# A change to a kernel

A Trainium2 kernel in Tile for eight cores. Each change is traced through the code before it is run; then its result is given, and at the end why.

## The inputs

From the reference program:

~~~python
kernel_name = 'mk_seq_preln_d1_jaxref_r4_c3c013'
~~~

The reference program's inputs, by name, type and shape, before any split over the cores:

~~~text
L0_attn_x: bfloat16 [4, 2048, 512]
L0_attn_time_maa_k: bfloat16 [1, 1, 512]
L0_attn_time_maa_v: bfloat16 [1, 1, 512]
L0_attn_time_maa_r: bfloat16 [1, 1, 512]
L0_attn_time_maa_g: bfloat16 [1, 1, 512]
L0_attn_time_decay: bfloat16 [32, 1]
L0_attn_time_faaaa: bfloat16 [32, 1]
L0_attn_Wr: bfloat16 [512, 512]
L0_attn_Wk: bfloat16 [512, 512]
L0_attn_Wv: bfloat16 [512, 512]
L0_attn_Wg: bfloat16 [512, 512]
L0_attn_Wo: bfloat16 [512, 512]
L0_attn_gamma: bfloat16 [512]
L0_attn_beta: bfloat16 [512]
L0_ffn_W0: bfloat16 [2048, 512]
L0_ffn_bias0: bfloat16 [2048]
L0_ffn_W1: bfloat16 [512, 2048]
L0_ffn_bias1: bfloat16 [512]
~~~

## The kernel

This version passes the check below.

~~~python
from concourse import mybir, bass
BF = mybir.dt.bfloat16
F32 = mybir.dt.float32
I32 = mybir.dt.int32
ALU = mybir.AluOpType
ACT = mybir.ActivationFunctionType
AX = mybir.AxisListType
P = 128
C = 512
NB = 4
NT = 8
H = 32
NF = 16
EPS_LN = 1e-5
EPS_GN = 1e-5 * 144
def input_shard_spec():
    return {}
def kernel(tc, ins, outs):
    nc = tc.nc
    ins = {k: v[tuple(slice(None) for _ in v.shape)] for k, v in ins.items()}
    outs = [o[tuple(slice(None) for _ in o.shape)] for o in outs]
    out = outs[0]
    V, S, G, PE = nc.vector, nc.scalar, nc.gpsimd, nc.tensor
    from contextlib import ExitStack
    with ExitStack() as es:
        sb = es.enter_context(tc.sbuf_pool(name="sb", bufs=1))
        wk = es.enter_context(tc.sbuf_pool(name="wk", bufs=2))
        ps = es.enter_context(tc.psum_pool(name="ps", bufs=1))
        dr = es.enter_context(tc.tile_pool(name="dr", bufs=1, space=bass.MemoryType.DRAM))
        es.enter_context(tc.manual_schedule(engines={mybir.EngineType.Pool}))
        es_early = ExitStack()
        ea = es_early.enter_context(tc.sbuf_pool(name="ea", bufs=1))
        tpb = ps.tile([P, 512], F32, name="tpb")
        half = [0]
        def pmm(name, tag="mm", dt=F32):
            if tag == "tp":
                half[0] ^= 1
                t = tpb[:, 256 * half[0]:256 * half[0] + 256]
                return t if dt == F32 else t.bitcast(dt)
            n = 512 * (1 if dt == F32 else 2)
            return ps.tile([P, n], dt, name=name, tag=tag, bufs={"mm": 3, "sc": 2, "y": 2}[tag])
        def x4(name):
            return ea.tile([P, NB, 512], BF, name=name, tag="x4", bufs=4)
        pid_s = nc.sync.partition_id()
        xf = ins["L0_attn_x"].flatten_outer_dims()
        x = sb.tile([P, NT, C], BF, name="x")
        xh = ea.tile([1, C], BF, name="xh")
        for a, z in ((0, 2), (2, 4), (4, 6), (6, 8)):
            src = xf[bass.ds(pid_s * 1024 + a * P, (z - a) * P), :].rearrange("(t p) c -> p t c", p=P)
            nc.sync.dma_start(x[:, a:z, :], src)
            if a == 0:
                nc.sync.dma_start(xh[:], xf[bass.ds((pid_s * 1024 + 8191) % 8192, 1), :])
        def wT_load(pool, name, nb_out, nb_in):
            t = pool.tile([P, nb_in, nb_out * P], BF, name="wT_" + name)
            nc.sync.dma_start_transpose(t[:], ins[name])
            return t
        td = ins["L0_attn_time_decay"].flatten()
        tdm = ea.tile([8, NB], BF, name="tdm")
        nc.gpsimd.dma_start(tdm[:], td.rearrange("(b h) -> h b", h=8))
        tdu = ea.tile([P, 2, H], BF, name="tdu")
        nc.gpsimd.dma_start(tdu[:, 0, :], td.partition_broadcast(P))
        nc.gpsimd.dma_start(tdu[:, 1, :], ins["L0_attn_time_faaaa"].flatten().partition_broadcast(P))
        vr = ea.tile([16, P], BF, name="vr")
        vr2 = ea.tile([24, P], BF, name="vr2")
        for i, n in enumerate(["time_maa_k", "time_maa_v", "time_maa_r", "time_maa_g"]):
            nc.scalar.dma_start(vr[4 * i:4 * i + 4, :], ins["L0_attn_" + n].flatten().rearrange("(b p) -> b p", p=P))
        wv_nat = x4("wv_nat")
        nc.scalar.dma_start(wv_nat[:], ins["L0_attn_Wv"].rearrange("(o p) c -> p o c", p=P))
        wkT = wT_load(ea, "L0_attn_Wk", 4, 4)
        wrT = wT_load(ea, "L0_attn_Wr", 4, 4)
        wgT = wT_load(ea, "L0_attn_Wg", 4, 4)
        woT = wT_load(sb, "L0_attn_Wo", 4, 4)
        w0T = wT_load(sb, "L0_ffn_W0", NF, 4)
        w1T = wT_load(sb, "L0_ffn_W1", 4, NF)
        first = ExitStack()
        first.enter_context(tc.manual_schedule(engines={mybir.EngineType.PE, mybir.EngineType.Activation, mybir.EngineType.DVE}))
        warm = sb.tile([P, 256], BF, name="warm")
        V.memset(warm[:], 0.5)
        ident = sb.tile([P, P], BF, name="ident")
        V.memset(ident[:], 1.0)
        blk = sb.tile([P, 8, 16], BF, name="blk")
        V.memset(blk[:], 1.0)
        sel = ea.tile([8, P], BF, name="sel")
        V.memset(sel[:], 1.0)
        It = ea.tile([P, 64], BF, name="It")
        V.memset(It[:], 1.0)
        alt = ea.tile([P, 4, 2], F32, name="alt")
        V.memset(alt[:, :, 0:1], 0.0)
        V.memset(alt[:, :, 1:2], 1.0)
        G.affine_select(out=ident[:], in_=ident[:], pattern=[[1, P]], compare_op=ALU.is_equal, fill=0.0, base=0, channel_multiplier=-1)
        G.affine_select(out=blk[:], in_=blk[:], pattern=[[-16, 8], [0, 16]], compare_op=ALU.is_ge, fill=0.0, base=0, channel_multiplier=1)
        G.affine_select(out=blk[:], in_=blk[:], pattern=[[16, 8], [0, 16]], compare_op=ALU.is_ge, fill=0.0, base=15, channel_multiplier=-1)
        G.affine_select(out=sel[:], in_=sel[:], pattern=[[1, P]], compare_op=ALU.is_ge, fill=0.0, base=0, channel_multiplier=-16)
        G.affine_select(out=sel[:], in_=sel[:], pattern=[[-1, P]], compare_op=ALU.is_ge, fill=0.0, base=15, channel_multiplier=16)
        pid_v = nc.vector.partition_id()
        hm = sb.tile([P, 1], F32, name="hm")
        V.tensor_copy(hm[:], alt[:].rearrange("p a b -> p (a b)")[:, bass.ds(pid_v, 1)])
        hmb = ea.tile([1, 1], BF, name="hmb")
        V.tensor_copy(hmb[:], hm[0:1, :])
        cen = ea.tile([P, P], BF, name="cen")
        V.scalar_tensor_tensor(cen[:], blk[:].rearrange("p a b -> p (a b)"), -1.0 / 16, ident[:], ALU.mult, ALU.add)
        par = sb.tile([P, 2], F32, name="par")
        V.tensor_reduce(par[:], blk[:, :, 0:1].rearrange("p (g two) o -> p two (g o)", two=2), AX.X, ALU.add)
        e63 = ea.tile([P, 1], F32, name="e63")
        c64 = ea.tile([P, 17], F32, name="c64")
        ci = ea.tile([P, 64], F32, name="ci")
        Et = ea.tile([P, 64], F32, name="Et")
        for q in range(2):
            r = slice(64 * q, 64 * q + 64)
            G.iota(e63[r, :], [[0, 1]], base=63, channel_multiplier=-1, allow_small_or_imprecise_dtypes=True)
            G.iota(Et[r, :], [[1, 64]], base=-1, channel_multiplier=-1, allow_small_or_imprecise_dtypes=True)
            G.affine_select(out=It[r, :], in_=It[r, :], pattern=[[1, 64]], compare_op=ALU.is_equal, fill=0.0, base=0, channel_multiplier=-1)
        for q in range(2):
            r = slice(64 * q, 64 * q + 64)
            G.affine_select(out=Et[r, :], in_=Et[r, :], pattern=[[1, 64]], compare_op=ALU.is_gt, fill=1e34, base=0, channel_multiplier=-1)
        G.iota(c64[:], [[64, 17]], base=0, channel_multiplier=0, allow_small_or_imprecise_dtypes=True)
        G.iota(ci[:], [[1, 64]], base=0, channel_multiplier=0, allow_small_or_imprecise_dtypes=True)
        v = sb.tile([P, NT, C], BF, name="v")
        nc.gpsimd.dma_start(vr2[0:4, :], ins["L0_attn_gamma"].rearrange("(b p) -> b p", p=P))
        nc.gpsimd.dma_start(vr2[4:8, :], ins["L0_attn_beta"].rearrange("(b p) -> b p", p=P))
        nc.gpsimd.dma_start(vr2[8:24, :], ins["L0_ffn_bias0"].rearrange("(b p) -> b p", p=P))
        b1bc = sb.tile([P, C], BF, name="b1bc")
        nc.gpsimd.dma_start(b1bc[:], ins["L0_ffn_bias1"].partition_broadcast(P))
        def rsqrt_steps(o, var, n, scale, eps, tag):
            v = wk.tile([P, n], F32, name="rs_v" + tag, bufs=2)
            b = wk.tile([P, n], F32, name="rs_b" + tag, bufs=2)
            y = wk.tile([P, n], F32, name="rs_y" + tag, bufs=2)
            y2 = wk.tile([P, n], F32, name="rs_z" + tag, bufs=2)
            yield V.tensor_scalar(v[:], var, 0.5 * scale, 0.5 * eps, ALU.mult, ALU.add)
            yield V.tensor_scalar(y[:].bitcast(I32), v[:].bitcast(I32), -0.5, 1597463007.0 - 4194304.0, ALU.mult, ALU.add)
            for src, dst in ((y[:], y2[:]), (y2[:], o)):
                if n == 1:
                    yield V.tensor_scalar(b[:], src, src, v[:], ALU.mult, ALU.mult)
                    yield V.tensor_scalar(dst, b[:], 1.5, src, ALU.subtract, ALU.mult)
                else:
                    yield V.tensor_tensor(b[:], src, src, ALU.mult)
                    yield V.tensor_tensor(b[:], b[:], v[:], ALU.mult)
                    yield V.scalar_tensor_tensor(dst, b[:], 1.5, src, ALU.subtract, ALU.mult)
        def weave(steps, work):
            work = list(work)
            for _ in steps:
                if work:
                    work.pop(0)()
            for fn in work:
                fn()
        lwrow = ea.tile([P, H], F32, name="lwrow")
        lwP = ea.tile([P, NB], F32, name="lwP")
        kwt = ea.tile([P, H, 16], BF, name="kwt")
        w64 = sb.tile([P, 17, NB], F32, name="w64")
        rwt = sb.tile([P, NB, 64], BF, name="rwt")
        vec = sb.tile([P, 40], F32, name="vec")
        def w64_table():
            for b in range(NB):
                S.activation(w64[:, :, b], c64[:], ACT.Exp, scale=lwP[:, b:b + 1])
        def rw_table():
            for b in range(NB):
                S.activation(rwt[:, b, :], ci[:], ACT.Exp, scale=lwP[:, b:b + 1])
        def late_vectors():
            vt2 = pmm("vt2", "tp", BF)
            PE.transpose(vt2[:, 0:24], vr2[:], ident[0:24, 0:24])
            V.tensor_copy(vec[:, 16:40], vt2[:, 0:24])
        def maa(i, b):
            return vec[:, 4 * i + b:4 * i + b + 1]
        wvT = ea.tile([P, NB, C], BF, name="wvT")
        def wv_centre(b):
            t = pmm("wvp")
            for o in range(4):
                PE.matmul(t[:, o * P:(o + 1) * P], wv_nat[:, o, b * P:(b + 1) * P], cen[:], start=True, stop=True)
            S.copy(wvT[:, b, :], t[:])
        O = 8
        xT = ea.tile([P, NB, 1024 + O], BF, name="xT")
        dT = ea.tile([P, NB, 1024], BF, name="dT")
        mv = ea.tile([P, NT + 1, 2], F32, name="mv")
        rst = ea.tile([P, NT + 1], F32, name="rst")
        V.memset(mv[:, 0, :], 1.0)
        xnh = ea.tile([1, C], BF, name="xnh")
        kT = sb.tile([P, NB, 1024], BF, name="kT")
        Sall = ea.tile([P, 17, NB, 32], F32, name="Sall")
        V.memset(Sall[:, 0], 0.0)
        D = sb.tile([P, 4, 8, 64], BF, name="D")
        xkvs, kvs = {}, {}
        dparts = {}
        def decay_a(g):
            lwg = lwrow[:].rearrange("p (b g q) -> p g b q", b=4, g=4, q=2)[:, g]
            da = wk.tile([P, 4, 2, 64], F32, name="da", tag="f2k", bufs=2)
            Eb = Et[:].unsqueeze(1).unsqueeze(1).to_broadcast([P, 4, 2, 64])
            G.tensor_tensor(da[:], lwg.unsqueeze(3).to_broadcast([P, 4, 2, 64]), Eb, ALU.mult)
            dparts["a", g] = da
        def decay_b(g):
            S.activation(D[:, g], dparts["a", g][:].rearrange("p b q i -> p (b q) i"), ACT.Exp)
        def decay_u(g):
            ug = tdu[:, 1, :].rearrange("p (b g q) -> p g b q", b=4, g=4, q=2)[:, g]
            Ib = It[:].unsqueeze(1).unsqueeze(1).to_broadcast([P, 4, 2, 64])
            ud = ea.tile([P, 4, 2, 64], BF, name="ud", bufs=3)
            G.tensor_tensor(ud[:], ug.unsqueeze(3).to_broadcast([P, 4, 2, 64]), Ib, ALU.mult)
            dparts[g] = ud
        def decay_table(g):
            V.tensor_tensor(D[:, g], D[:, g], dparts[g][:].rearrange("p b q i -> p (b q) i"), ALU.add)
        sts = {}
        def stats_a(i):
            sts[i] = wk.tile([P, 6], F32, name="st", bufs=4)
            V.bn_stats(sts[i][:], x[:, i, :])
        def stats_b(i):
            V.bn_aggr(mv[:, 1 + i, :], sts[i][:])
        def stats(i):
            stats_a(i)
            stats_b(i)
        def halo_stats():
            xq = ea.tile([1, C], BF, name="xq")
            sums = ea.tile([1, 3], F32, name="sums")
            S.activation(xq[:], xh[:], ACT.Copy, accum_out=sums[:, 0:1])
            S.activation(sums[:, 1:2], sums[:, 0:1], ACT.Copy, scale=-1.0 / C)
            S.activation(xq[:], xh[:], ACT.Square, bias=sums[:, 1:2], accum_out=sums[:, 2:3])
            S.activation(mv[0:1, 0, 1:2], sums[:, 2:3], ACT.Copy, scale=1.0 / C)
            S.activation(mv[0:1, 0, 0:1], sums[:, 1:2], ACT.Copy, scale=-1.0)
        def inv_std(q0, q1):
            c0 = 2 * q0 + (1 if q0 else 0)
            c1 = 2 * q1 + 3
            return rsqrt_steps(rst[:, c0:c1], mv[:, c0:c1, 1], c1 - c0, 1.0, EPS_LN, "lhmn"[q0])
        tps = {}
        def ln_apply(i):
            xi = ea.tile([P, C], BF, name="xn", bufs=3)
            V.tensor_scalar(xi[:], x[:, i, :], mv[:, 1 + i, 0:1], rst[:, 1 + i:2 + i], ALU.subtract, ALU.mult)
            tps[i] = xi
        def ln_transpose(q):
            tps["t", q] = tp = pmm("xtp", "mm", BF)
            for j, i in enumerate((2 * q, 2 * q + 1)):
                for b in range(NB):
                    PE.transpose(tp[:, b * 256 + j * P:b * 256 + (j + 1) * P], tps[i][:, b * P:(b + 1) * P], ident[:])
        def ln_copy(q):
            S.copy(xT[:, :, O + q * 256:O + (q + 1) * 256], tps["t", q][:].rearrange("p (b t) -> p b t", b=NB))
        def shift_diff(q, E):
            lo, hi = q * 256, (q + 1) * 256
            E.tensor_tensor(dT[:, :, lo:hi], xT[:, :, O + lo - 1:O + hi - 1], xT[:, :, O + lo:O + hi], ALU.subtract)
        def mix_alloc(q):
            xkv = x4("xkv")
            xkvs[q] = xkv[:, :, 0:256], xkv[:, :, 256:512]
        later = []
        def run_later():
            while later:
                later.pop(0)()
        def k_mix(q):
            lo, hi = q * 256, (q + 1) * 256
            xk = xkvs[q][0]
            na = 2 if q == 0 else 4
            def add(a, z):
                V.tensor_tensor(xk[:, a:z], xk[:, a:z], xT[:, a:z, O + lo:O + hi], ALU.add)
            for b in range(na, NB):
                later.append(lambda b=b: S.activation(xk[:, b, :], dT[:, b, lo:hi], ACT.Copy, scale=maa(0, b)))
            mul = [lambda b=b: V.tensor_scalar(xk[:, b, :], dT[:, b, lo:hi], maa(0, b), None, ALU.mult) for b in range(na)]
            if q:
                return mul + [lambda: add(0, 4)]
            run_later()
            return mul + [lambda: add(0, 2), lambda: add(2, 4)]
        def v_mix(q):
            lo, hi = q * 256, (q + 1) * 256
            for b in range(NB):
                S.activation(xkvs[q][1][:, b, :], dT[:, b, lo:hi], ACT.Copy, scale=maa(1, b))
        def v_add(q):
            lo, hi = q * 256, (q + 1) * 256
            xv = xkvs[q][1]
            G.tensor_tensor(xv, xv, xT[:, :, O + lo:O + hi], ALU.add)
        def k_proj(q, m):
            lo, hi = q * 256, (q + 1) * 256
            t = pmm("kp")
            for mm in range(2):
                for b in range(NB):
                    PE.matmul(t[:, mm * 256:mm * 256 + 256], wkT[:, b, (m + mm) * P:(m + mm + 1) * P], xkvs[q][0][:, b, :], start=(b == 0), stop=(b == NB - 1))
            S.copy(kT[:, m:m + 2, lo:hi], t[:].rearrange("p (m t) -> p m t", m=2))
        def v_proj(q, j):
            i = 2 * q + j
            t = pmm("vp", "sc")
            for b in range(NB):
                PE.matmul(t[:], xkvs[q][1][:, b, j * P:(j + 1) * P], wvT[:, b, :], start=(b == 0), stop=(b == NB - 1))
            S.copy(v[:, i, :], t[:])
        def kw_transpose(i):
            kvs["t", i] = tk = pmm("tk", "tp", BF)
            for b in range(NB):
                PE.transpose(tk[:, b * P:(b + 1) * P], kT[:, b, i * P:(i + 1) * P], ident[:])
        def kw_scale(i):
            kw = wk.tile([P, C], BF, name="kw", bufs=3)
            V.tensor_tensor(kw[:], kvs["t", i][:, 0:C], kwt[:].rearrange("p h n -> p (h n)"), ALU.mult)
            kvs[i] = kw
        def kv_outer(q):
            kvs["kv", q] = kv = [pmm("kv", "y") for _ in range(2)]
            for j in range(2):
                i = 2 * q + j
                for p in range(16):
                    b, g = p // 4, p % 4
                    for h in range(2):
                        r = slice(64 * h, 64 * h + 64)
                        PE.matmul(kv[h][32 * g:32 * g + 32, j * 128 + b * 32:j * 128 + b * 32 + 32], kvs[i][r, 32 * p:32 * p + 32],
                                  v[r, i, 32 * p:32 * p + 32], start=True, stop=True, tile_position=(64 * h, 32 * g))
        def state_steps(q):
            for j in range(2):
                for h in range(2):
                    c = 4 * q + 2 * j + h
                    yield V.tensor_tensor(Sall[:, c + 1], Sall[:, c], w64[:, 1, :].unsqueeze(2).to_broadcast([P, NB, 32]), ALU.mult)
                    yield V.tensor_tensor(Sall[:, c + 1], Sall[:, c + 1], kvs["kv", q][h][:, j * 128:(j + 1) * 128].rearrange("p (b c) -> p b c", b=4), ALU.add)
        rT = sb.tile([P, NB, 1024], BF, name="rT")
        gT = sb.tile([P, NB, 1024], BF, name="gT")
        rg = {}
        def r_mix(hf):
            lo, hi = hf * 512, (hf + 1) * 512
            rg[0, hf] = xr = x4("xr")
            if hf == 0:
                mul = [lambda b=b: V.tensor_scalar(xr[:, b, :], dT[:, b, lo:hi], maa(2, b), None, ALU.mult) for b in range(NB)]
            else:
                mul = [lambda b=b: S.activation(xr[:, b, :], dT[:, b, lo:hi], ACT.Copy, scale=maa(2, b)) for b in range(NB)]
            cut = [(G if b < 2 else V, b, b + 1) for b in range(4)] if hf else ((G, 0, 3), (V, 3, 4))
            return mul + [lambda E=E, a=a, z=z: E.tensor_tensor(xr[:, a:z, :], xr[:, a:z, :], xT[:, a:z, O + lo:O + hi], ALU.add) for E, a, z in cut]
        def g_mix(hf):
            lo, hi = hf * 512, (hf + 1) * 512
            rg[1, hf] = xg = x4("xg")
            mul = [lambda b=b: S.activation(xg[:, b, :], dT[:, b, lo:hi], ACT.Copy, scale=maa(3, b)) for b in range(NB)]
            cut = [(G if b < 2 else V, b, b + 1) for b in range(4)] if hf else ((G, 0, 2), (V, 2, 4))
            return mul + [lambda E=E, a=a, z=z: E.tensor_tensor(xg[:, a:z, :], xg[:, a:z, :], xT[:, a:z, O + lo:O + hi], ALU.add) for E, a, z in cut]
        def run(fns):
            for fn in fns:
                fn()
        def rg_proj(k, hf, m):
            w = wgT if k else wrT
            rg["t", k, hf, m] = t = pmm("rgp")
            for b in range(NB):
                PE.matmul(t[:], w[:, b, m * P:(m + 1) * P], rg[k, hf][:, b, :], start=(b == 0), stop=(b == NB - 1))
        def rg_copy(k, hf, m):
            lo, hi = hf * 512, (hf + 1) * 512
            if k:
                S.activation(gT[:, m, lo:hi], rg["t", k, hf, m][:], ACT.Silu)
            else:
                S.copy(rT[:, m, lo:hi], rg["t", k, hf, m][:])
        wps = pmm("wps", "y")
        def warm_up(n):
            for _ in range(n):
                PE.matmul(wps[:, 0:256], warm[:, 0:P], warm[:], start=True, stop=True)
        warm_up(26)
        halo_stats()
        S.activation(lwrow[:], tdu[:, 0, :], ACT.Exp)
        lp = pmm("lp", "tp")
        PE.matmul(lp[:, 0:NB], sel[:], tdm[:], start=True, stop=True)
        S.activation(lwP[:], lp[:, 0:NB], ACT.Exp)
        stats(0)
        stats(1)
        weave(inv_std(0, 0), [lambda: V.tensor_scalar(lwrow[:], lwrow[:], 1e4, 1e-30, ALU.min, ALU.max),
                              lambda: V.tensor_scalar(lwrow[:], lwrow[:], -1.0, None, ALU.mult),
                              lambda: V.tensor_scalar(lwP[:], lwP[:], 1e4, -1.0, ALU.min, ALU.mult)])
        decay_a(0)
        decay_a(1)
        for b in range(3):
            wv_centre(b)
        S.activation(kwt[:], lwrow[:].unsqueeze(2).to_broadcast([P, H, 16]), ACT.Exp, scale=e63[:])
        ln_apply(0)
        ln_apply(1)
        V.tensor_scalar(xnh[:], xh[:], mv[0:1, 0, 0:1], rst[0:1, 0:1], ALU.subtract, ALU.mult)
        ln_transpose(0)
        hp = pmm("hp", "tp")
        for b in range(NB):
            PE.matmul(hp[:, b:b + 1], xnh[0:1, b * P:(b + 1) * P], hmb[0:1, 0:1], start=True, stop=True)
        ln_copy(0)
        wv_centre(3)
        vt = pmm("vt", "tp", BF)
        PE.transpose(vt[:, 0:16], vr[:], ident[0:16, 0:16])
        warm_up(22)
        stats_a(2)
        V.tensor_copy(xT[:, :, O - 1:O], hp[:, 0:NB].unsqueeze(2))
        stats_a(3)
        V.tensor_copy(vec[:, 0:16], vt[:, 0:16])
        mix_alloc(0)
        shift_diff(0, V)
        stats_b(2)
        stats_b(3)
        km = k_mix(0)
        weave(inv_std(1, 1), km)
        v_mix(0)
        v_add(0)
        decay_u(0)
        decay_u(1)
        ln_apply(2)
        ln_apply(3)
        k_proj(0, 0)
        ln_transpose(1)
        ln_copy(1)
        k_proj(0, 2)
        stats(4)
        stats(5)
        mix_alloc(1)
        weave(inv_std(2, 2), [lambda: shift_diff(1, V)] + k_mix(1))
        v_mix(1)
        v_add(1)
        decay_u(2)
        v_proj(0, 0)
        v_proj(0, 1)
        ln_apply(4)
        ln_apply(5)
        stats(6)
        stats(7)
        kw_transpose(0)
        kw_transpose(1)
        kw_scale(0)
        kw_scale(1)
        decay_b(0)
        k_proj(1, 0)
        ln_transpose(2)
        ln_copy(2)
        k_proj(1, 2)
        w64_table()
        mix_alloc(2)
        weave(inv_std(3, 3), [lambda: shift_diff(2, V)] + k_mix(2))
        v_mix(2)
        v_add(2)
        v_proj(1, 0)
        v_proj(1, 1)
        decay_b(1)
        decay_a(2)
        decay_a(3)
        kw_transpose(2)
        kw_transpose(3)
        kv_outer(0)
        weave(state_steps(0), [lambda: ln_apply(6), lambda: ln_apply(7), lambda: kw_scale(2), lambda: kw_scale(3), lambda: decay_table(0)])
        decay_u(3)
        k_proj(2, 0)
        ln_transpose(3)
        ln_copy(3)
        k_proj(2, 2)
        mix_alloc(3)
        run([lambda: shift_diff(3, V)] + k_mix(3))
        v_mix(3)
        v_add(3)
        v_proj(2, 0)
        kv_outer(1)
        v_proj(2, 1)
        decay_b(2)
        decay_b(3)
        kw_transpose(4)
        kw_transpose(5)
        xr0 = r_mix(0)
        weave(state_steps(1), xr0[:2] + [lambda: kw_scale(4), lambda: kw_scale(5)] + xr0[2:])
        k_proj(3, 0)
        k_proj(3, 2)
        xg0 = g_mix(0)
        v_proj(3, 0)
        rw_table()
        kv_outer(2)
        kw_transpose(6)
        kw_transpose(7)
        v_proj(3, 1)
        weave(state_steps(2), [lambda: None, lambda: kw_scale(6), lambda: kw_scale(7)])
        decay_table(1)
        xg0[0]()
        xg0[1]()
        xg0[4]()
        xg0[2]()
        xg0[3]()
        rg_proj(0, 0, 0)
        rg_copy(0, 0, 0)
        kv_outer(3)
        Sx = ea.tile([P, 9, NB * 32], BF, name="Sx")
        Sme = ea.tile([P, NB * 32], BF, name="Sme")
        V.memset(Sx[:, 0], 0.0)
        weave(state_steps(3), [])
        V.tensor_copy(Sme[:], Sall[:, 16].rearrange("p b c -> p (b c)"))
        xg0[5]()
        xg1 = g_mix(1)
        for m in (1, 2, 3):
            rg_proj(0, 0, m)
            rg_copy(0, 0, m)
        tload = ea.tile([P, 2], F32, name="tload")
        S.activation(tload[:, 0:1], par[:, 0:1], ACT.Silu)
        late_vectors()
        with tc.collective(replica_groups=[list(range(8))], shared_outs=[Sx[:]], sems=1) as cc:
            n = cc.remote_dma_broadcast_einops(Sx[:, 1:9, :], Sme[:], remote_sem=cc.sems[0], repeat="R p f -> S p R f")
            cc.wait_inc(cc.sems[0], n, acquire=[Sx[:]])
        Sin = ea.tile([P, NB, 32], F32, name="Sin")
        sc3 = sb.tile([P, 16, NB, 32], BF, name="sc3")
        sc2s = {}
        def take_state():
            marks["Sin"] = name_of(V.tensor_scalar(Sin[:].rearrange("p b c -> p (b c)"), Sx[:].rearrange("p r f -> p (r f)")[:, bass.ds(pid_v * 128, 128)], hm[:], None, ALU.mult))
        def states_a(c, n, E):
            sc2s[c] = sc2 = ea.tile([P, 4, NB, 32], F32, name="sc2", bufs=1)
            E.tensor_tensor(sc2[:, 0:n], w64[:, c:c + n, :].unsqueeze(3).to_broadcast([P, n, NB, 32]),
                            Sin[:].unsqueeze(1).to_broadcast([P, n, NB, 32]), ALU.mult)
        def states_b(c, n, E):
            E.tensor_tensor(sc3[:, c:c + n], sc2s[c][:, 0:n], Sall[:, c:c + n], ALU.add)
        smask = blk[:].rearrange("p a b -> p (a b)").rearrange("p (g c) -> p g c", g=4)
        x1s, zTs = {}, {}
        marks = {}
        NOSYNC = mybir.DependencyInfo(mybir.DependencyClass.NoSync, mybir.DependencyReason.DATA)
        def name_of(inst):
            return (inst.ins if hasattr(inst, "ins") else inst).name
        def hold(inst, mark):
            if mark in marks:
                tc.add_manual_dep(inst.ins if hasattr(inst, "ins") else inst, marks[mark], NOSYNC, reason="earlier tiles first")
        def attn(i, t0, when=None):
            ts = slice(i * P, (i + 1) * P)
            L = {}
            rTi = rT[:, :, ts].rearrange("p b (q i) -> p b q i", q=2)
            out = []
            def at(key, t):
                def put(fn):
                    out.append((when[key] if when and key in when else t0 + t, fn))
                    return fn
                return put
            for s in range(2):
                @at(f"rAB{s}", -2.4 + 0.6 * s)
                def _(s=s):
                    if s == 0:
                        L["rAB"] = wk.tile([P, NB, 2, 2, 64], BF, name="rAB", bufs=2)
                    if i == 0 or i >= 3:
                        m = V.tensor_scalar(L["rAB"][:, :, :, s, :], rTi, par[:, s:s + 1], None, ALU.mult)
                    else:
                        m = S.activation(L["rAB"][:, :, :, s, :], rTi, ACT.Copy, scale=par[:, s:s + 1])
                    if i >= 4:
                        hold(m, "x2_2")
            @at("rw", -6.0)
            def _():
                L["rw"] = wk.tile([P, NB, 2, 64], BF, name="rw", bufs=2)
                m = G.tensor_tensor(L["rw"][:], rTi, rwt[:].unsqueeze(2).to_broadcast([P, NB, 2, 64]), ALU.mult)
            for gs, t in (((0, 1), 0.0), ((2, 3), 0.8)):
                @at(f"sc{gs[0]}", t)
                def _(gs=gs):
                    for g in gs:
                        L["t", g] = pmm("scp", "sc" if i or gs[0] == 0 else "y")
                    for b in range(NB):
                        for g in gs:
                            for q in range(2):
                                c = 2 * i + q
                                PE.matmul(L["t", g][64 * q:64 * q + 64, b * 128:(b + 1) * 128], kT[32 * g:32 * g + 32, b, c * 64:c * 64 + 64],
                                          L["rAB"][32 * g:32 * g + 32, b, q].rearrange("p a i -> p (a i)"), start=True, stop=True,
                                          tile_position=(32 * g, 64 * q))
            for g in range(4):
                @at(f"m{g}", 0.6 + 0.6 * g)
                def _(g=g):
                    L[g] = a = wk.tile([P, NB, 2, 64], BF, name="attm", bufs=5)
                    m = V.tensor_tensor(a[:].rearrange("p b q i -> p (b q) i"), L["t", g][:].rearrange("p (h i) -> p h i", i=64), D[:, g], ALU.mult)
                    if i >= 4:
                        hold(m, f"x2_{i - 2}")
            @at("sbd", -5.5)
            def _():
                L["sbd"] = sbd = wk.tile([P, 2, NB, 4, 32], BF, name="sbd", bufs=2)
                (G if i >= 2 else V).tensor_tensor(sbd[:].rearrange("p q b g c -> p (q b) g c"),
                                sc3[:, 2 * i:2 * i + 2].rearrange("p q b c -> p (q b) c").unsqueeze(2).to_broadcast([P, 8, 4, 32]),
                                smask.unsqueeze(1).to_broadcast([P, 8, 4, 32]), ALU.mult)
            for gs, t in (((0, 1), 3.2), ((2, 3), 3.8)):
                @at(f"av{gs[0]}", t)
                def _(gs=gs):
                    if gs[0] == 0:
                        L["yp"] = pmm("yp", "y")
                    for g in gs:
                        for b in range(NB):
                            for s in range(2):
                                h = 8 * b + 2 * g + s
                                for q in range(2):
                                    r = slice(64 * q, 64 * q + 64)
                                    PE.matmul(L["yp"][r, h * 16:h * 16 + 16], L[g][r, b, s, :], v[r, i, h * 16:h * 16 + 16], start=(h == 0), stop=False,
                                              tile_position=(64 * q, 64 * q), skip_group_check=True)
            @at("inter", 4.4)
            def _():
                for b in range(NB):
                    for q in range(2):
                        PE.matmul(L["yp"][64 * q:64 * q + 64, b * P:(b + 1) * P], L["rw"][:, b, q],
                                  L["sbd"][:, q, b].rearrange("p g c -> p (g c)"), start=False, stop=True, tile_position=(0, 64 * q),
                                  skip_group_check=True)
            @at("ysq", 4.9)
            def _():
                L["ysq"] = wk.tile([P, C], F32, name="ysq", tag="f2k", bufs=2)
                S.activation(L["ysq"][:], L["yp"][:], ACT.Square)
            @at("ysb", 5.4)
            def _():
                L["ysb"] = wk.tile([P, C], BF, name="ysb", bufs=2)
                marks[f"ysb{i}"] = name_of(S.copy(L["ysb"][:], L["yp"][:]))
            @at("vs", 5.6)
            def _():
                L["vs"] = wk.tile([P, H], F32, name="vs", bufs=2)
                L["rs"] = wk.tile([P, H], F32, name="rs", bufs=2)
                m = V.tensor_reduce(L["vs"][:], L["ysq"][:].rearrange("p (h n) -> p h n", n=16), AX.X, ALU.add)
                if i >= 4:
                    hold(m, f"x2_{i - 1}")
                L["gn"] = rsqrt_steps(L["rs"][:], L["vs"][:], H, 1.0 / 16, EPS_GN, "g")
            for k in range(8):
                at(f"gn{k}", 6.4 + 0.22 * k)(lambda: next(L["gn"]))
            @at("yn", 8.5)
            def _():
                L["yn"] = yn = wk.tile([P, C], BF, name="yn", bufs=2)
                marks[f"yn{i}"] = name_of(V.tensor_tensor(yn[:].rearrange("p (h n) -> p h n", n=16), L["ysb"][:].rearrange("p (h n) -> p h n", n=16),
                                L["rs"][:].unsqueeze(2).to_broadcast([P, H, 16]), ALU.mult))
            @at("gt", 9.2)
            def _():
                L["ty"] = ty = pmm("ty", "tp", BF)
                for b in range(NB):
                    PE.transpose(ty[:, b * P:(b + 1) * P], L["yn"][:, b * P:(b + 1) * P], ident[:])
            for b in range(NB):
                @at(f"zn{b}", 9.7 + 0.35 * b)
                def _(b=b):
                    if b == 0:
                        L["zn"] = wk.tile([P, NB, P], BF, name="zn", bufs=2)
                    S.activation(L["zn"][:, b, :], L["ty"][:, b * P:(b + 1) * P], ACT.Identity, bias=vec[:, 20 + b:21 + b], scale=vec[:, 16 + b:17 + b])
            zcuts = ((0, 2), (2, 4)) if i in (1, 2) else ((0, 4),)
            for a, e in zcuts:
                @at(f"z{a}", 11.2)
                def _(a=a, e=e):
                    if a == 0:
                        L["z"] = wk.tile([P, NB, P], BF, name="z", bufs=2)
                    V.tensor_tensor(L["z"][:, a:e], L["zn"][:, a:e], gT[:, a:e, ts], ALU.mult)
            @at("op", 11.8)
            def _():
                L["o"] = o = pmm("op", "y")
                for b in range(NB):
                    PE.matmul(o[:], L["z"][:, b, :], woT[:, b, :], start=(b == 0), stop=(b == NB - 1))
            @at("x1", 13.0)
            def _():
                L["x1"] = wk.tile([P, C], BF, name="x1", bufs=2)
                V.tensor_tensor(L["x1"][:], L["o"][:], x[:, i, :], ALU.add)
            @at("st", 13.7)
            def _():
                L["st"] = wk.tile([P, 6], F32, name="st2", bufs=2)
                V.bn_stats(L["st"][:], L["x1"][:])
            @at("mv", 14.4)
            def _():
                L["mv"] = wk.tile([P, 2], F32, name="mv2", bufs=2)
                V.bn_aggr(L["mv"][:], L["st"][:])
                L["rs2"] = wk.tile([P, 1], F32, name="rs2", bufs=2)
                L["ln"] = rsqrt_steps(L["rs2"][:], L["mv"][:, 1:2], 1, 1.0, EPS_LN, "2")
            for k in range(6):
                at(f"ln{k}", 14.6 + 0.22 * k)(lambda: next(L["ln"]))
            @at("x1b", 15.5)
            def _():
                x1s[i] = wk.tile([P, C], BF, name="x1b", bufs=5)
                G.tensor_tensor(x1s[i][:], L["x1"][:], b1bc[:], ALU.add)
            @at("x2", 16.7)
            def _():
                L["x2"] = wk.tile([P, C], BF, name="x2", bufs=2)
                marks[f"x2_{i}"] = name_of(V.tensor_scalar(L["x2"][:], L["x1"][:], L["mv"][:, 0:1], L["rs2"][:], ALU.subtract, ALU.mult))
            @at("tz", 17.2)
            def _():
                zTs[i] = wk.tile([P, NB, P], BF, name="zT", bufs=3)
                L["tz"] = tz = pmm("tz", "tp", BF)
                for b in range(NB):
                    PE.transpose(tz[:, b * P:(b + 1) * P], L["x2"][:, b * P:(b + 1) * P], ident[:])
            @at("zt", 17.6)
            def _():
                marks[f"zt{i}"] = name_of(S.copy(zTs[i][:], L["tz"][:, 0:512].rearrange("p (b t) -> p b t", b=NB)))
            return out
        la, pieces, cc = None, None, None
        of = out.flatten_outer_dims().rearrange("(r t p) c -> r t p c", r=8, t=NT)
        NDR = 2
        HALF = (0, 256), (256, 512)
        cuts = {i: HALF if i >= 6 else ((0, C),) for i in range(NT)}
        parts = [(i, c0, c1) for i in range(NT) for c0, c1 in cuts[i]]
        def send(i, ot, c0, c1):
            k = parts.index((i, c0, c1))
            sem = cc.sems[k]
            n = cc.remote_dma_broadcast_einops(pieces[k][:], ot[:, c0:c1], remote_sem=sem, repeat="R p f -> S R p f" if k < NDR else "R p f -> S p R f")
            cc.wait_inc(sem, n, acquire=[pieces[k][:]])
            nc.sync.dma_start(of[:, i] if k < NDR else of[:, i, :, c0:c1].rearrange("r p c -> p r c"), pieces[k][:])
        def ffn(i):
            L = {}
            def up(f):
                if f == 0:
                    L["h"] = la.tile([P, NF, P], BF, name="hT", bufs=3)
                L["t"] = t = pmm("fp")
                for o in range(2):
                    for b in range(NB):
                        PE.matmul(t[:, o * P:(o + 1) * P], w0T[:, b, (f + o) * P:(f + o + 1) * P], zTs[i][:, b, :], start=(b == 0), stop=(b == NB - 1))
                for o in range(2):
                    S.activation(L["h"][:, f + o, :], t[:, o * P:(o + 1) * P], ACT.Gelu, bias=vec[:, 24 + f + o:25 + f + o])
            def down(f, n, c0, c1):
                if f == 0:
                    L["e", c0] = pmm("ep")
                    if c0 == 0:
                        L["ot"] = la.tile([P, C], BF, name="ot", bufs=4)
                for f in range(f, f + n):
                    PE.matmul(L["e", c0][:, c0:c1], L["h"][:, f, :], w1T[:, f, c0:c1], start=(f == 0), stop=(f == NF - 1))
                if f == NF - 1:
                    V.tensor_tensor(L["ot"][:, c0:c1], L["e", c0][:, c0:c1], x1s[i][:, c0:c1], ALU.add)
                    send(i, L["ot"], c0, c1)
            ups = [lambda f=f: up(f) for f in range(0, NF, 2)]
            n = 2 * len(cuts[i])
            return ups, [lambda f=f, c0=c0, c1=c1: down(f, n, c0, c1) for c0, c1 in cuts[i] for f in range(0, NF, n)]
        units = []
        def spread(work, t0, t1):
            for k, fn in enumerate(work):
                units.append((t0 + (t1 - t0) * k / len(work), fn))
        def chain(key, n, t0, dt=0.22):
            return {f"{key}{k}": t0 + dt * k for k in range(n)}
        first_tiles = [
            dict(rAB0=0.0, rAB1=0.3, sc0=0.6, m0=1.0, m1=1.6, sc2=0.7, m2=2.5, m3=3.1, rw=0.15, av0=3.55, av2=3.56, sbd=5.9, inter=5.95,
                 ysq=7.0, ysb=7.5, vs=7.6, **chain("gn", 8, 8.2, 0.2), yn=9.9, gt=10.0, **chain("zn", 4, 10.01, 0.01), z0=10.5, op=11.01, x1=12.6,
                 st=12.7, mv=13.41, **chain("ln", 6, 14.0, 0.1), x1b=15.3, x2=14.91, tz=15.0, zt=15.1),
            dict(rAB0=0.1, rAB1=0.4, sc0=3.45, m0=6.1, m1=6.6, rw=8.1, sc2=8.05, m2=10.7, m3=11.3, sbd=11.9, av0=11.95, av2=12.1,
                 inter=13.9, ysq=14.05, ysb=14.1, vs=14.35, **chain("gn", 8, 15.0, 0.15), yn=16.5, gt=19.75, **chain("zn", 4, 19.76, 0.01), z0=20.25, z2=20.45, op=23.5,
                 x1=25.2, st=25.9, mv=26.5, **chain("ln", 6, 26.7), x1b=25.5, x2=28.0, tz=28.3, zt=28.4),
            dict(rAB0=10.3, rAB1=10.4, sc0=11.92, m0=12.8, m1=13.4, sc2=13.95, rw=13.0, sbd=14.0, m2=14.95, m3=15.2, av0=18.9, av2=18.95,
                 inter=18.97, ysq=18.98, ysb=18.99, vs=19.0, **chain("gn", 8, 19.1, 0.2), yn=21.5, gt=24.1, **chain("zn", 4, 24.11, 0.01), z0=26.54, z2=26.55, op=26.6,
                 x1=29.4, st=30.1, mv=30.8, **chain("ln", 6, 31.0), x1b=30.0, x2=32.3, tz=32.7, zt=32.8),
            dict(rAB0=25.3, rAB1=25.4, sc0=26.0, m0=28.1, m1=28.2, sc2=28.8, rw=28.0, sbd=28.5, m2=32.4, m3=32.5, av0=33.0, av2=33.1,
                 inter=33.2, ysq=34.0, ysb=34.3, vs=34.5)]
        early = dict(rAB0=-4.8, rAB1=-4.2, sc0=-2.6, m0=-2.0, m1=-1.4, sc2=-1.2, m2=-0.8, m3=-0.2)
        for i, t0 in enumerate([0.0, 0.0, 15.7, 28.3, 38.5, 49.0, 59.5, 70.0]):
            units += attn(i, t0, first_tiles[i] if i < 4 else {key: t0 + t for key, t in early.items()})
        units.append((3.0, take_state))
        for c, n, t, E in ((0, 2, 3.05, V), (2, 2, 5.4, G), (4, 4, 5.9, G), (8, 4, 14.2, G), (12, 4, 16.0, G)):
            units += [(t, lambda c=c, n=n, E=E: states_a(c, n, E)), (t + 0.15, lambda c=c, n=n, E=E: states_b(c, n, E))]
        units += list(zip((0.35, 1.0, 2.0, 2.05, 0.36, 1.01, 7.2, 7.21), xg1))
        units += [(0.31, lambda: decay_table(2)), (0.32, lambda: decay_table(3))]
        xr1 = r_mix(1)
        units += list(zip((7.55, 7.56, 7.9, 7.95, 7.8, 7.92, 9.92, 9.93), xr1))
        for k, hf, ts in ((1, 0, (-0.2, 0.8, 2.3, 5.9)), (1, 1, (7.3, 8.1, 9.0, 11.0)), (0, 1, (10.2, 11.5, 14.0, 14.9))):
            for m, t in enumerate(ts):
                units += [(t, lambda k=k, hf=hf, m=m: rg_proj(k, hf, m)), (min(t + (1.5 if t in (5.9, 11.0) else 1.15), 18.0), lambda k=k, hf=hf, m=m: rg_copy(k, hf, m))]
        units.append((13.0, lambda: S.activation(tload[:, 1:2], par[:, 0:1], ACT.Gelu)))
        ups, downs = zip(*[ffn(i) for i in range(NT)])
        units += list(zip((19.0, 19.7, 20.2, 22.6, 23.4, 24.05, 25.3, 26.5), ups[0]))
        spread(downs[0], 27.4, 33.6)
        spread(ups[1], 28.6, 35.5)
        for i, t0, t1 in ((2, 35.5, 46.0), (3, 46.0, 57.0), (4, 57.0, 68.0), (5, 68.0, 79.0), (6, 79.0, 89.5)):
            spread(ups[i], t0, t1)
            spread(downs[i - 1], t0 - 0.7, (t1 if i < 6 else 84.5) - 0.7)
        spread(downs[6], 90.0, 94.0)
        spread(ups[7], 94.0, 98.0)
        spread(downs[7], 98.0, 102.0)
        units.sort(key=lambda u: u[0])
        cces = ExitStack()
        for t, fn in units:
            if t >= 32.9:
                first.close()
            if la is None and t >= 18.15:
                es_early.close()
                la = es.enter_context(tc.sbuf_pool(name="la", bufs=1))
                pieces = [dr.tile([8, P, C], BF, name=f"piece{i}") if i < NDR else la.tile([P, 8, c1 - c0], BF, name=f"piece{i}")
                          for i, (_, c0, c1) in enumerate(parts)]
                cc = cces.enter_context(tc.collective(replica_groups=[list(range(8))], shared_outs=[p[:] for p in pieces], sems=len(parts)))
            fn()
        cces.close()
~~~

## The check

Each version is built for the chip and then run in the instruction-level simulator with its race detector on. The run must end, and the outputs must be finite and agree with the reference within bounds. A version can fail by a data race, a semaphore race, a deadlock, NaN or inf, wrong values, a read of memory that it has not written, or a refusal by the build. The simulator fills memory that was never written with NaN and refuses most reads of bytes that still belong to an earlier tile. Tile gives a tile its slot at its first write; tiles of one tag take their slots in the order in which the code first writes them, while other ready work may be reordered; a deadlock over slots is found when the kernel is built. The race detector takes semaphore waits and drains, with what follows from them, as order. Queue order serves between TensorE's matmuls and transposes, except in the row-tile case below; on another engine it does not order a compute instruction's write after an earlier compute instruction's read, whatever the distance. It also counts as data races, when nothing orders them, two engines on one PSUM bank and 32-partition quadrant, reads included; two matmuls from different row tiles of one tiling mode into one bank and quadrant; and two Pool instructions in which different Q7 cores both read or both write the same 16 partitions, the cores being counted from each operand's start partition. A wait on an engine's compute instruction covers its earlier compute instructions. Most reads of SBUF or PSUM bytes last written under another tensor's name are refused, padding included.

## Change 1, to the kernel above

~~~diff
--- before.py
+++ after.py
@@ -242,14 +242,14 @@
         def k_mix(q):
             lo, hi = q * 256, (q + 1) * 256
             xk = xkvs[q][0]
-            na = 2 if q == 0 else 4
+            na = (2, 3, 4, 4)[q]
             def add(a, z):
                 V.tensor_tensor(xk[:, a:z], xk[:, a:z], xT[:, a:z, O + lo:O + hi], ALU.add)
             for b in range(na, NB):
                 later.append(lambda b=b: S.activation(xk[:, b, :], dT[:, b, lo:hi], ACT.Copy, scale=maa(0, b)))
             mul = [lambda b=b: V.tensor_scalar(xk[:, b, :], dT[:, b, lo:hi], maa(0, b), None, ALU.mult) for b in range(na)]
             if q:
-                return mul + [lambda: add(0, 4)]
+                return [lambda: (run_later(), mul[0]())] + mul[1:] + [lambda: add(0, 4)]
             run_later()
             return mul + [lambda: add(0, 2), lambda: add(2, 4)]
         def v_mix(q):
@@ -259,7 +259,8 @@
         def v_add(q):
             lo, hi = q * 256, (q + 1) * 256
             xv = xkvs[q][1]
-            G.tensor_tensor(xv, xv, xT[:, :, O + lo:O + hi], ALU.add)
+            for a, z in ((0, 2), (2, 4)) if q == 0 else ((0, 4),):
+                G.tensor_tensor(xv[:, a:z], xv[:, a:z], xT[:, a:z, O + lo:O + hi], ALU.add)
         def k_proj(q, m):
             lo, hi = q * 256, (q + 1) * 256
             t = pmm("kp")
~~~

### Trace

1. The hunks in order.
   - `na = (2, 3, 4, 4)[q]` alters only q=1, from 4 to 3: block b=3 of `xk` (the left half of the tag `x4` tile of q=1) moves from a VectorE multiply to a ScalarE Copy with `scale=maa(0, 3)`.
   - The return for q>0 wraps `mul[0]` in a lambda that first calls `run_later()`. It touches the shared list `later`.
   - `v_add` at q=0 becomes two GpSimd adds over blocks 0:2 and 2:4 of `xv`. No PSUM bank, explicit semaphore, tag or tile size changes.

2. Contents of `later` by hand.
   - q=0: na=2, b=2 and 3 are appended, the inline `run_later()` empties the list, and two multiplies and two adds are returned. This is as before.
   - q=1: na=3, b=3 is appended, and `mul` holds b=0,1,2. The returned list has the wrapper, `mul[1]`, `mul[2]` and `add(0,4)`.
   - q=2 and q=3: na=4, nothing is appended, and the wrapper finds an empty list.
   
   Does a lambda bind the wrong call's values? `b=b` is a default, and `xk`, `lo`, `hi` and `mul` are locals of each call. `mul[1:]` is a fresh list and `mul` is not mutated. Every block of each quarter is scaled exactly once.

3. Is `dT` read before it is written at q=1? The call is `weave(inv_std(2, 2), [lambda: shift_diff(1, V)] + k_mix(1))`. Building the list only appends to `later`; no instruction is issued. `inv_std(2,2)` has c0=5, c1=7, n=2, so it yields 2+3+3=8 steps, and there are five work items. After step 1 comes `shift_diff(1, V)`, which writes `dT[:, :, 256:512]`. After step 2 the wrapper issues the Copy of `dT[:, 3, 256:512]` and then the multiply of block 0. After steps 3, 4 and 5 come blocks 1 and 2 and the add. The read is traced after its writer, so Tile records the RAW edge from VectorE to ScalarE. This closes on the position of `shift_diff` at the head of the list.

4. Does `add(0, 4)` see block 3 finished? The add reads and writes `xk[:, 0:4]`. The ScalarE write of block 3 is traced three work items earlier, so Tile puts a cross-engine wait on it. `k_proj(1, 0)` is traced later and reads the add's output. `xT[:, 0:4, 264:520]` was written by `ln_copy(1)`. No access is left unordered.

5. Can ScalarE and VectorE now wait on each other? Under `first`, both run in traced order. The new Copy follows `ln_copy(1)` and the copy in `k_proj(0, 2)`, and it waits on `shift_diff(1, V)`. That instruction needs `ln_copy(1)`, already ahead on ScalarE. The copy in `k_proj(0, 2)` needs PE work on `xkvs[0][0]`, whose VectorE adds are traced long before. The VectorE add waits on the new Copy, which waits on nothing traced after itself. Every edge points backwards in the trace, so no cycle forms.

6. Does the first writer of the q=1 `x4` tile disturb its slot? The tag has four slots. First writes run in the order `wv_nat`, `xkv` 0, `xkv` 1, `xkv` 2, and only `xkv` 3 reuses a slot. The first writer of `xkv` 1 is now ScalarE, but the order of tiles is the same and a slot is free. The later reuse by `xr` 1 or similar waits on a release that depends on all accessors, the Copy included.

7. Is the new Copy legal and equal in value? Input and output are bf16 in SBUF, with a `[P,1]` fp32 scale `vec[:, 3:4]`, written by `V.tensor_copy(vec[:, 0:16], vt[:, 0:16])` before q=0. The Trainium skill's ScalarE page gives `func(scale * in + bias)` in fp32, so Copy yields the same product, rounded to bf16.

8. The split add at q=0: the conditional expression binds over the whole iterable, giving (0,2),(2,4) for q=0 and (0,4) otherwise. `xv[:, a:z]` is `[P, 2, 256]`, as is the `xT` slice at columns 8:264. The in-place access is element for element.
   
   Could the two Pool instructions race across Q7 cores? Both start at partition 0 and span 128, so core k keeps partitions 16k to 16k+15 in both, as the Trainium skill's GPSIMD page has it. The blocks are disjoint, and neither add reads the other's output.
   
   The first add may start after `v_mix` blocks 0 and 1 while ScalarE writes 2 and 3; those bytes differ. `v_proj(0, 0)` reads block b in separate matmuls, each traced after both adds, so each waits on its writer. GpSimd operands are all SBUF.

9. Weighing: no fault was found in scaling, ordering, slots, operands or Q7 ownership. The riskiest new access is the deferred ScalarE read of `dT[:, 3, 256:512]`; it is closed by `return [lambda: (run_later(), mul[0]())] + ...`, which runs only after the `shift_diff(1, V)` item. The version is expected to pass.

Verdict before the run: it passes the check (chance of passing: 95 in 100).

### Result

The version passed the check.

## Why change 1 passed

A near version read memory that it had not written, or went out of bounds:

~~~text
concourse.bass_interp.WorkerFailure: Worker process crashed during simulation: 1 (exit code 1), 2 (exit code 1), 3 (exit code 1), 4 (exit code 1), 5 (exit code 1), 6 (exit code 1), 7 (exit code 1), 8 (exit code 1)
Worker 1 raised RuntimeError: Attempt to read data for sbuf tensor dT_207 (id: 43) accessed memory that's uninitialized
(The other workers' errors are in this exception's `raised`, and on stderr.)
~~~

From that version to this one:

~~~diff
--- before.py
+++ after.py
@@ -250,6 +250,5 @@
             mul = [lambda b=b: V.tensor_scalar(xk[:, b, :], dT[:, b, lo:hi], maa(0, b), None, ALU.mult) for b in range(na)]
             if q:
-                run_later()
-                return mul + [lambda: add(0, 4)]
+                return [lambda: (run_later(), mul[0]())] + mul[1:] + [lambda: add(0, 4)]
             run_later()
             return mul + [lambda: add(0, 2), lambda: add(2, 4)]
~~~

The easiest place to break was the time at which the deferred block is traced. With `na = (2, 3, 4, 4)[q]`, q=1 puts one ScalarE Copy of `dT[:, 3, 256:512]` into `later`. The list for q=1 is built inside `weave(inv_std(2, 2), [lambda: shift_diff(1, V)] + k_mix(1))`, so the body of `k_mix(1)` runs before `weave` calls anything, `shift_diff(1, V)` included.

The near version called `run_later()` in that body. Its Copy was therefore issued before any instruction had written columns 256:512 of `dT`; only `shift_diff(0, V)`, columns 0:256, had run. Its message names just this tensor: `sbuf tensor dT_207` "accessed memory that's uninitialized". Tile takes dependencies from the traced order, so a read traced before its writer gets no wait on it.

In the passing version `return [lambda: (run_later(), mul[0]())] + mul[1:] + [lambda: add(0, 4)]` delays the call until `weave` pops the second item, after `shift_diff(1, V)`. The Copy then waits for the subtraction, and `add(0, 4)`, traced later, waits for the Copy. The deciding rule comes from the code's evaluation order and the checker's rule on unwritten memory, confirmed by the message.

On a chip. No chip run of this version is shown, and a pass in the simulator leaves that open.

The trace in hindsight. Step 3 decided it: building the list issues nothing, and the wrapper runs after `shift_diff(1, V)`. Its count of eight `inv_std(2, 2)` steps against five work items recounts correctly.

Step 6 is false in "only `xkv` 3 reuses a slot". The tag has four slots and `wv_nat`, `xkv` 0, 1 and 2 fill them, but `xkv` 3 is the fifth tile and the two `xr` and two `xg` tiles follow, so five tiles reuse slots. Its "`xr` 1 or similar" left the reuser open: if slots are reused in turn, the slot of `xkv` 1 goes to the seventh tile, `xg` 0. The conclusion holds, since `xkv` 1 is the third tile, in a free slot.

The pass settles the doubts about a wait cycle and the split Pool add in the simulator.

To carry over. When a change defers instructions through a list of closures, check whether the list is drained while the work list is being built or when its items run, and that the producer's item comes before the drain.
